# A change to a kernel

A Trainium2 kernel in Tile. Each change is traced through the code before it is run; then its result is given, and at the end why.

## The inputs

The reference program's inputs, by name, type and shape:

~~~text
L0_attn_a_x: float32 [4, 512, 128]
L0_attn_a_W: float32 [400, 128]
L0_attn_b_Wi: float32 [128, 128]
L0_attn_b_Wf: float32 [128, 128]
L0_attn_b_Wg: float32 [128, 128]
L0_attn_b_conv_i: float32 [128, 4]
L0_attn_b_conv_f: float32 [128, 4]
L0_attn_b_g_norm_weight: float32 [128]
L0_attn_b_Wo: float32 [128, 128]
L0_ffn_gate_w: float32 [8, 128]
L0_ffn_expert_bias: float32 [8]
L0_ffn_w1: float32 [8, 128, 352]
L0_ffn_w2: float32 [8, 352, 128]
L0_ffn_w3: float32 [8, 128, 352]
~~~

## The kernel

This version passes the check below.

~~~python
from contextlib import ExitStack
import concourse.bass as bass
import concourse.tile as tile
from concourse import mybir
from concourse.masks import make_identity
from concourse._compat import with_exitstack
FP = mybir.dt.float32
BF = mybir.dt.bfloat16
I32 = mybir.dt.int32
AF = mybir.ActivationFunctionType
ALU = mybir.AluOpType
AX = mybir.AxisListType
PSUM = bass.MemoryType.PSUM
P = 128
LN_EPS = 1e-5
ATT_EPS = 1e-7
RMS_EPS = 1e-5
NEG = -30000.0
LOW = -3.0e38
@with_exitstack
def kernel_body(
    ctx: ExitStack,
    tc: tile.TileContext,
    x: bass.AP,
    W: bass.AP,
    Wi: bass.AP,
    Wf: bass.AP,
    Wg: bass.AP,
    conv_i: bass.AP,
    conv_f: bass.AP,
    g_norm: bass.AP,
    Wo: bass.AP,
    gate_w: bass.AP,
    expert_bias: bass.AP,
    w1: bass.AP,
    w2: bass.AP,
    w3: bass.AP,
    out: bass.AP,
):
    nc = tc.nc
    B, T, C = x.shape
    NB = T // P
    NH = W.shape[0] - 3 * C
    HS = C // NH
    HV = HS + 1
    NG = NH // 4
    NE, _, HID = w1.shape
    CK = conv_i.shape[1]
    FCH = [(f, min(P, HID - f)) for f in range(0, HID, P)]
    assert T == 4 * P and C == P and HS == 8
    const = ctx.enter_context(tc.tile_pool(name="const", bufs=1))
    resid = ctx.enter_context(tc.tile_pool(name="resid", bufs=2 * B))
    lnp = ctx.enter_context(tc.tile_pool(name="ln", bufs=2))
    xs = []
    for b in range(B):
        xb = resid.tile([P, NB, C], FP, tag="x", name=f"x0_{b}")
        nc.sync.dma_start(out=xb, in_=x[b].rearrange("(n p) c -> p n c", p=P))
        xs.append(xb)
    wnat = const.tile([P, 2 * NG + 2, C], FP, tag="wnat", name="wnat")
    nc.vector.memset(wnat, 0.0)
    for qk in range(2):
        rows = W[qk * C : (qk + 1) * C, :].rearrange("(g j d) c -> j d g c", j=4, d=HS)
        for j in range(4):
            nc.scalar.dma_start(
                out=wnat[32 * j : 32 * j + HS, qk * NG : (qk + 1) * NG, :], in_=rows[j]
            )
    nc.scalar.dma_start(out=wnat[:, 2 * NG, :], in_=W[2 * C : 3 * C, :])
    nc.scalar.dma_start(out=wnat[:NH, 2 * NG + 1, :], in_=W[3 * C : 3 * C + NH, :])
    gnat = const.tile([NE, C], FP, tag="gnat", name="gnat")
    nc.scalar.dma_start(out=gnat, in_=gate_w)
    bias8 = const.tile([P, NE], FP, tag="bias8", name="bias8")
    nc.scalar.dma_start(out=bias8, in_=expert_bias.partition_broadcast(P))
    w1s = const.tile([P, NE, HID], FP, tag="w1s", name="w1s")
    w3s = const.tile([P, NE, HID], FP, tag="w3s", name="w3s")
    w2s = const.tile([P, NE, len(FCH), C], FP, tag="w2s", name="w2s")
    nc.sync.dma_start(out=w1s, in_=w1.rearrange("e c f -> c e f"))
    nc.sync.dma_start(out=w3s, in_=w3.rearrange("e c f -> c e f"))
    for k, (f0, fn) in enumerate(FCH):
        nc.sync.dma_start(
            out=w2s[:fn, :, k, :], in_=w2[:, f0 : f0 + fn, :].rearrange("e f c -> f e c")
        )
    hw = const.tile([P, 4, C], FP, tag="hw", name="hw")
    for k, w in enumerate((Wi, Wf, Wg, Wo)):
        nc.sync.dma_start(out=hw[:, k, :], in_=w)
    cw = const.tile([P, 2, CK], FP, tag="cw", name="cw")
    nc.sync.dma_start(out=cw[:, 0, :], in_=conv_i)
    nc.sync.dma_start(out=cw[:, 1, :], in_=conv_f)
    gn = const.tile([P, 1], FP, tag="gn", name="gn")
    nc.sync.dma_start(out=gn, in_=g_norm.unsqueeze(1))
    ident = const.tile([P, P], FP, tag="ident", name="ident")
    make_identity(nc, ident)
    ones = const.tile([P, P], FP, tag="ones", name="ones")
    nc.gpsimd.memset(ones, 1.0)
    upto = const.tile([P, P], FP, tag="upto", name="upto")
    nc.gpsimd.affine_select(
        out=upto, in_=ones, pattern=[[1, P]], compare_op=ALU.is_ge, fill=0.0,
        base=0, channel_multiplier=-1,
    )
    after = const.tile([P, P], FP, tag="after", name="after")
    nc.gpsimd.affine_select(
        out=after, in_=ones, pattern=[[-1, P]], compare_op=ALU.is_gt, fill=0.0,
        base=0, channel_multiplier=1,
    )
    negm = const.tile([P, P], FP, tag="negm", name="negm")
    nc.vector.tensor_scalar(negm, upto, -NEG, NEG, ALU.mult, ALU.add)
    negm4 = const.tile([P, 4, P], BF, tag="negm4", name="negm4")
    nc.vector.tensor_copy(negm4, negm.unsqueeze(1).to_broadcast([P, 4, P]))
    identb = const.tile([P, P], BF, tag="identb", name="identb")
    nc.vector.tensor_copy(identb, ident)
    eps = const.tile([P, 1], FP, tag="eps", name="eps")
    nc.vector.memset(eps, LN_EPS)
    reps = const.tile([P, 1], FP, tag="reps", name="reps")
    nc.vector.memset(reps, RMS_EPS)
    aeps = const.tile([P, 1], FP, tag="aeps", name="aeps")
    nc.vector.memset(aeps, ATT_EPS)
    eidx = const.tile([P, NE], FP, tag="eidx", name="eidx")
    for e in range(NE):
        nc.gpsimd.memset(eidx[:, e : e + 1], float(e - NE))
    def center(xb, ss, nm):
        sm = lnp.tile([P, NB], FP, tag="ln_sm", name=f"sm_{nm}")
        nc.vector.tensor_reduce(sm, xb, AX.X, ALU.add)
        nc.vector.tensor_scalar_mul(sm, sm, 1.0 / C)
        xc = lnp.tile([P, NB, C], FP, tag="ln_xc", name=f"xc_{nm}", bufs=B)
        nc.vector.tensor_tensor(
            xc, xb, sm.unsqueeze(2).to_broadcast([P, NB, C]), ALU.subtract
        )
        sq = lnp.tile([P, NB, C], FP, tag="ln_sq", name=f"sq_{nm}")
        nc.scalar.activation(sq, xc, AF.Square)
        nc.vector.tensor_reduce(ss, sq, AX.X, ALU.add)
        return xc
    def inv_std(ss, n, nm):
        nc.scalar.activation(ss, ss, AF.Sqrt, bias=eps, scale=1.0 / C)
        nc.vector.reciprocal(ss, ss)
    def scaled(xc, rs, nm):
        xn = lnp.tile([P, NB, C], FP, tag="ln_xn", name=f"xn_{nm}")
        nc.vector.tensor_tensor(
            xn, xc, rs.unsqueeze(2).to_broadcast([P, NB, C]), ALU.mult
        )
        return xn
    def transposed(pool, tag, dst, xn, nm):
        ps = pool.tile([P, NB, C], FP, tag=tag, name=f"ps_{nm}")
        for n in range(NB):
            nc.tensor.transpose(ps[:, n, :], xn[:, n, :], ident)
        nc.scalar.copy(dst, ps.rearrange("p n c -> p (n c)"))
    def attention():
        ctx_a = ExitStack()
        ap1 = ctx_a.enter_context(tc.tile_pool(name="a1", bufs=1))
        ap2 = ctx_a.enter_context(tc.tile_pool(name="a2", bufs=2))
        ap3 = ctx_a.enter_context(tc.tile_pool(name="a3", bufs=3))
        ps_m = ctx_a.enter_context(tc.tile_pool(name="pa_m", bufs=2, space=PSUM))
        ps_s = ctx_a.enter_context(tc.tile_pool(name="pa_s", bufs=2, space=PSUM))
        ps_o = ctx_a.enter_context(tc.tile_pool(name="pa_o", bufs=1, space=PSUM))
        wT = ap1.tile([P, 2 * NG + 2, P], FP, tag="wT", name="wT")
        for k0 in range(0, 2 * NG + 2, 4):
            kn = min(4, 2 * NG + 2 - k0)
            pw = ps_m.tile([P, 4, P], FP, tag="m", name=f"pw_{k0}")
            for k in range(kn):
                nc.tensor.transpose(pw[:, k, :], wnat[:, k0 + k, :], ident)
            nc.vector.tensor_copy(wT[:, k0 : k0 + kn, :], pw[:, :kn, :])
        od = ps_o.tile([P, T], FP, tag="od", name="od")
        oo = ps_o.tile([P, (NB - 1) * P], FP, tag="oo", name="oo")
        nc.vector.memset(od, 0.0)
        nc.vector.memset(oo, 0.0)
        ss = ap1.tile([P, B, NB], FP, tag="ss", name="ss_a")
        xcs = [center(xs[b], ss[:, b, :], f"a{b}") for b in range(B)]
        inv_std(ss, B * NB, "a")
        xnT = []
        pr = ps_m.tile([P, B * NB, NH], FP, tag="m", name="pr")
        for b in range(B):
            xn = scaled(xcs[b], ss[:, b, :], f"a{b}")
            t = ap1.tile([P, T], FP, tag=f"xnT{b}", name=f"xnT_{b}")
            transposed(ps_s, "s", t, xn, f"a{b}")
            xnT.append(t)
            for n in range(NB):
                nc.tensor.matmul(
                    pr[:, b * NB + n, :], t[:, n * P : (n + 1) * P],
                    wT[:, 2 * NG + 1, :NH], start=True, stop=True,
                )
        lg = ap1.tile([P, B * NB, NH], FP, tag="lg", name="lg")
        rneg = ap1.tile([P, B * NB, NH], FP, tag="rneg", name="rneg")
        nc.vector.tensor_scalar(lg, pr, 0.0, None, ALU.min)
        nc.vector.scalar_tensor_tensor(rneg, lg, 2.0, pr, ALU.mult, ALU.subtract)
        nc.scalar.activation(rneg, rneg, AF.Exp)
        nc.scalar.activation(rneg, rneg, AF.Ln, bias=ones[:, 0:1])
        nc.vector.tensor_tensor(lg, lg, rneg, ALU.subtract)
        pairs = [(i, j) for i in range(1, NB) for j in range(i)]
        def per_batch(b):
            v = ap2.tile([P, NB, NH, HV], FP, tag="v", name=f"v_{b}")
            o = ap2.tile([P, len(pairs), NH, HV], FP, tag="vo", name=f"vo_{b}")
            nc.gpsimd.memset(v[:, :, :, HS:HV], 1.0)
            pv = ps_m.tile([P, NB, C], FP, tag="m", name=f"pv_{b}")
            for n in range(NB):
                nc.tensor.matmul(
                    pv[:, n, :], xnT[b][:, n * P : (n + 1) * P], wT[:, 2 * NG, :],
                    start=True, stop=True,
                )
            nc.scalar.copy(
                v.rearrange("p n h w -> p (n h) w")[:, :, 0:HS],
                pv.rearrange("p n (h d) -> p (n h) d", d=HS),
            )
            pe = ps_m.tile([P, NB - 1 + len(pairs), NH], FP, tag="m", name=f"pe_{b}")
            for i in range(1, NB):
                nc.tensor.matmul(
                    pe[:, i - 1, :], upto, lg[:, b * NB + i, :], start=True, stop=True
                )
            for k, (i, j) in enumerate(pairs):
                for m in range(j, i):
                    nc.tensor.matmul(
                        pe[:, NB - 1 + k, :], after if m == j else ones,
                        lg[:, b * NB + m, :], start=(m == j), stop=(m == i - 1),
                    )
            ab = ap2.tile([P, NB - 1 + len(pairs), NH], FP, tag="ab", name=f"ab_{b}")
            nc.scalar.activation(ab, pe, AF.Exp)
            for k, (i, j) in enumerate(pairs):
                nc.gpsimd.tensor_tensor(
                    o[:, k, :, :], v[:, j, :, :],
                    ab[:, NB - 1 + k, :].unsqueeze(2).to_broadcast([P, NH, HV]), ALU.mult,
                )
            yb = ap2.tile([P, NB, NH, HV], FP, tag="yb", name=f"yb_{b}")
            return v, o, ab, yb
        def absolute(dst, src):
            nc.vector.tensor_scalar(
                dst.bitcast(I32), src.bitcast(I32), 0x7FFFFFFF, None, ALU.bitwise_and
            )
        SLOT = (0, 0, 2, 1)
        def front(b, g):
            qk = []
            for w in range(2):
                pq = ps_m.tile([P, T], FP, tag="m", name=f"pq_{b}_{g}_{w}")
                nc.tensor.matmul(pq, wT[:, w * NG + g, :], xnT[b], start=True, stop=True)
                t = ap3.tile([P, T], FP, tag=f"qk{w}", name=f"qk_{b}_{g}_{w}")
                if w == 0:
                    nc.scalar.copy(t, pq)
                else:
                    nc.vector.tensor_copy(t, pq)
                qk.append(t)
            qT, kT = qk
            ea = ap2.tile([P, 4, P], FP, tag="ea", name=f"ea_{b}_{g}")
            eb = ap2.tile([P, 4, NB - 1, P], FP, tag="eb", name=f"eb_{b}_{g}")
            for i in range(NB):
                lm = ap3.tile([P, 4, P], FP, tag="lm", name=f"lm_{b}_{g}_{i}")
                nc.gpsimd.tensor_tensor(
                    lm, upto.unsqueeze(1).to_broadcast([P, 4, P]),
                    lg[:, b * NB + i, 4 * g : 4 * g + 4].unsqueeze(2).to_broadcast([P, 4, P]),
                    ALU.mult,
                )
                pd = ps_m.tile([P, 4, P], FP, tag="m", name=f"pd_{b}_{g}_{i}")
                nc.tensor.matmul(pd, after, lm, start=True, stop=False)
                nc.tensor.matmul(pd, identb, negm4, start=False, stop=True)
                nc.scalar.activation(ea if i == 0 else eb[:, :, SLOT[i], :], pd, AF.Exp)
            pas, pbs = [], []
            for pp in range(2):
                sa = ps_s.tile([P, 2, T], FP, tag="s", name=f"sa_{b}_{g}_{pp}")
                for u in range(2):
                    r = slice(32 * (2 * pp + u), 32 * (2 * pp + u) + HS)
                    nc.tensor.matmul(sa[:, u, :], kT[r, 0:P], qT[r, :], start=True, stop=True)
                pa = ap2.tile([P, 2, T], FP, tag=f"pa{pp}", name=f"pa_{b}_{g}_{pp}")
                absolute(pa, sa)
                nc.scalar.activation(pa, pa, AF.Square, bias=aeps)
                nc.gpsimd.tensor_tensor(
                    pa[:, :, 0:P], pa[:, :, 0:P], ea[:, 2 * pp : 2 * pp + 2, :], ALU.mult
                )
                pas.append(pa)
                for u in range(2):
                    hh = 2 * pp + u
                    r = slice(32 * hh, 32 * hh + HS)
                    sb = ps_s.tile([P, 2, T], FP, tag="s", name=f"sb_{b}_{g}_{hh}")
                    for bank, c0, s, t0, t1 in (
                        (0, 0, 1, 2, 4), (0, 256, 1, 1, 2), (1, 0, 3, 3, 4), (1, 128, 2, 2, 4),
                    ):
                        nc.tensor.matmul(
                            sb[:, bank, c0 : c0 + (t1 - t0) * P], kT[r, s * P : (s + 1) * P],
                            qT[r, t0 * P : t1 * P], start=True, stop=True,
                        )
                    pb = ap2.tile([P, 2, 384], FP, tag=f"pb{hh}", name=f"pb_{b}_{g}_{hh}")
                    absolute(pb, sb[:, :, 0:384])
                    nc.scalar.activation(pb, pb, AF.Square, bias=aeps)
                    diag = pb.rearrange("p a c -> p (a c)")[:, 256:640]
                    nc.gpsimd.tensor_tensor(
                        diag, diag, eb[:, hh, :, :].rearrange("p i t -> p (i t)"), ALU.mult
                    )
                    pbs.append(pb.rearrange("p a c -> p (a c)"))
            return pas, pbs
        PCOL = {(1, 1): 256, (2, 1): 0, (3, 1): 128, (2, 2): 512, (3, 2): 640, (3, 3): 384}
        def back(b, g, v, o, ab, yb, pas, pbs):
            for hh in range(4):
                h = 4 * g + hh
                rows = slice(32 * hh, 32 * hh + HV)
                def p_of(i, j):
                    if j == 0:
                        return pas[hh // 2][:, hh % 2, i * P : (i + 1) * P]
                    return pbs[hh][:, PCOL[i, j] : PCOL[i, j] + P]
                for i in range(NB):
                    cols = slice(i * P, (i + 1) * P)
                    nc.tensor.matmul(
                        od[rows, cols], v[:, i, h, :], p_of(i, i), start=True, stop=True
                    )
                for i in range(1, NB):
                    cols = slice((i - 1) * P, i * P)
                    for j in range(i):
                        nc.tensor.matmul(
                            oo[rows, cols], o[:, pairs.index((i, j)), h, :], p_of(i, j),
                            start=(j == 0), stop=(j == i - 1),
                        )
            ods = ap2.tile([P, T], FP, tag="ods", name=f"ods_{b}_{g}")
            nc.scalar.copy(ods, od)
            oos = ap2.tile([P, (NB - 1) * P], FP, tag="oos", name=f"oos_{b}_{g}")
            nc.vector.tensor_copy(oos, oo)
            to = ps_m.tile([P, NB - 1, 4, 32], FP, tag="m", name=f"to_{b}_{g}")
            for i in range(NB - 1):
                nc.tensor.transpose(
                    to[:, i, :, :].rearrange("p h w -> p (h w)"),
                    oos[:, i * P : (i + 1) * P], ident,
                )
            yo = ap2.tile([P, NB - 1, 4, HV], FP, tag="yo", name=f"yo_{b}_{g}")
            nc.vector.tensor_tensor(
                yo, to[:, :, :, 0:HV],
                ab[:, 0 : NB - 1, 4 * g : 4 * g + 4].unsqueeze(3).to_broadcast(
                    [P, NB - 1, 4, HV]
                ),
                ALU.mult,
            )
            td = ps_m.tile([P, NB, 4, 32], FP, tag="m", name=f"td_{b}_{g}")
            for i in range(NB):
                nc.tensor.transpose(
                    td[:, i, :, :].rearrange("p h w -> p (h w)"),
                    ods[:, i * P : (i + 1) * P], ident,
                )
            hs = slice(4 * g, 4 * g + 4)
            nc.vector.tensor_copy(yb[:, 0, hs, :], td[:, 0, :, 0:HV])
            nc.vector.tensor_tensor(yb[:, 1:, hs, :], td[:, 1:, :, 0:HV], yo, ALU.add)
        def finish(b, yb):
            rc = ap2.tile([P, NB * NH], FP, tag="rc", name=f"rc_{b}")
            y = yb.rearrange("p n h w -> p (n h) w")
            nc.vector.reciprocal(rc, y[:, :, HS])
            ym = ap2.tile([P, NB * NH, HS], FP, tag="ym", name=f"ym_{b}")
            nc.vector.tensor_tensor(
                ym, y[:, :, 0:HS], rc.unsqueeze(2).to_broadcast([P, NB * NH, HS]), ALU.mult
            )
            xb = resid.tile([P, NB, C], FP, tag="x", name=f"x1_{b}")
            nc.vector.tensor_tensor(
                xb.rearrange("p n (h d) -> p (n h) d", d=HS),
                xs[b].rearrange("p n (h d) -> p (n h) d", d=HS), ym, ALU.add,
            )
            xs[b] = xb
        pending = None
        def flush():
            b, g, made, pa, pb = pending
            back(b, g, *made, pa, pb)
            if g == NG - 1:
                finish(b, made[-1])
        for b in range(B):
            made = per_batch(b)
            for g in range(NG):
                pa, pb = front(b, g)
                if pending is not None:
                    flush()
                pending = (b, g, made, pa, pb)
        flush()
        ctx_a.close()
    def ffn(gen, store):
        ctx_f = ExitStack()
        fp1 = ctx_f.enter_context(tc.tile_pool(name=f"f1_{gen}", bufs=1))
        fp2 = ctx_f.enter_context(tc.tile_pool(name=f"f2_{gen}", bufs=2))
        fp3 = ctx_f.enter_context(tc.tile_pool(name=f"f3_{gen}", bufs=3))
        ps_m = ctx_f.enter_context(tc.tile_pool(name=f"pf_m{gen}", bufs=2, space=PSUM))
        ps_a = ctx_f.enter_context(tc.tile_pool(name=f"pf_a{gen}", bufs=2, space=PSUM))
        ps_o = ctx_f.enter_context(tc.tile_pool(name=f"pf_o{gen}", bufs=2, space=PSUM))
        gT = fp1.tile([P, NE], FP, tag="gT", name=f"gT_{gen}")
        pg = ps_m.tile([P, NE], FP, tag="m", name=f"pg_{gen}")
        nc.tensor.transpose(pg, gnat, ident[:NE, :NE])
        nc.vector.tensor_copy(gT, pg)
        def prep(b):
            nm = f"{gen}_{b}"
            ss = fp2.tile([P, NB], FP, tag="ss", name=f"ss_{nm}")
            xc = center(xs[b], ss, nm)
            inv_std(ss, NB, nm)
            xn = scaled(xc, ss, nm)
            xnT = fp2.tile([P, T], FP, tag="xnT", name=f"xnT_{nm}")
            transposed(ps_m, "m", xnT, xn, nm)
            pl = ps_m.tile([P, NB, NE], FP, tag="m", name=f"pl_{nm}")
            for n in range(NB):
                nc.tensor.matmul(
                    pl[:, n, :], xnT[:, n * P : (n + 1) * P], gT, start=True, stop=True
                )
            def small(tag):
                return fp2.tile([P, NB, NE], FP, tag=tag, name=f"{tag}_{nm}")
            def col(tag):
                return fp2.tile([P, NB], FP, tag=tag, name=f"{tag}_{nm}")
            def wide(c):
                return c.unsqueeze(2).to_broadcast([P, NB, NE])
            sc, key, hot1, hot2, tmp = (small(t) for t in ("sc", "key", "hot1", "hot2", "tmp"))
            mx = col("mx")
            nc.vector.tensor_reduce(mx, pl, AX.X, ALU.max)
            nc.vector.tensor_tensor(sc, pl, wide(mx), ALU.subtract)
            nc.scalar.activation(sc, sc, AF.Exp)
            nc.vector.tensor_reduce(mx, sc, AX.X, ALU.add)
            nc.vector.reciprocal(mx, mx)
            nc.vector.tensor_tensor(sc, sc, wide(mx), ALU.mult)
            nc.vector.tensor_tensor(
                key, sc, bias8.unsqueeze(1).to_broadcast([P, NB, NE]), ALU.add
            )
            ids = eidx.unsqueeze(1).to_broadcast([P, NB, NE])
            best = col("best")
            for k, hot in enumerate((hot1, hot2)):
                if k:
                    nc.vector.scalar_tensor_tensor(key, hot1, LOW, key, ALU.mult, ALU.add)
                nc.vector.tensor_reduce(best, key, AX.X, ALU.max)
                nc.vector.tensor_tensor(tmp, key, wide(best), ALU.is_equal)
                nc.vector.tensor_tensor(tmp, tmp, ids, ALU.mult)
                nc.vector.tensor_reduce(best, tmp, AX.X, ALU.min)
                nc.vector.tensor_tensor(hot, wide(best), ids, ALU.is_equal)
            nc.vector.tensor_tensor(hot1, hot1, hot2, ALU.add)
            nc.vector.tensor_tensor(sc, sc, hot1, ALU.mult)
            xsT = fp2.tile([P, NE, T], FP, tag="xsT", name=f"xsT_{nm}")
            for n in range(NB):
                dg = fp2.tile([P, NE, P], FP, tag="dg", name=f"dg_{nm}_{n}")
                nc.gpsimd.tensor_tensor(
                    dg, ident.unsqueeze(1).to_broadcast([P, NE, P]),
                    sc[:, n, :].unsqueeze(2).to_broadcast([P, NE, P]), ALU.mult,
                )
                for q in range(0, NE, 4):
                    px = ps_m.tile([P, 4, P], FP, tag="m", name=f"px_{nm}_{n}_{q}")
                    nc.tensor.matmul(px, xn[:, n, :], dg[:, q : q + 4, :], start=True, stop=True)
                    nc.vector.tensor_copy(xsT[:, q : q + 4, n * P : (n + 1) * P], px)
            return xsT
        def experts(b, xsT):
            nm = f"{gen}_{b}"
            po = ps_o.tile([P, T], FP, tag="o", name=f"po_{nm}")
            last = NE * len(FCH) - 1
            waiting = []
            def second():
                u, e, k, fn, h = waiting.pop(0)
                nc.tensor.matmul(
                    po, w2s[:fn, e, k, :], h[:fn, :], start=(u == 0), stop=(u == last)
                )
            for e in range(NE):
                for k, (f0, fn) in enumerate(FCH):
                    u = e * len(FCH) + k
                    a1 = ps_a.tile([P, T], FP, tag="a1", name=f"a1_{nm}_{u}")
                    nc.tensor.matmul(
                        a1[:fn, :], w1s[:, e, f0 : f0 + fn], xsT[:, e, :], start=True, stop=True
                    )
                    a3 = ps_a.tile([P, T], FP, tag="a3", name=f"a3_{nm}_{u}")
                    nc.tensor.matmul(
                        a3[:fn, :], w3s[:, e, f0 : f0 + fn], xsT[:, e, :], start=True, stop=True
                    )
                    sl = fp3.tile([P, T], FP, tag="sl", name=f"sl_{nm}_{u}")
                    nc.scalar.activation(sl[:fn, :], a1[:fn, :], AF.Silu)
                    h = fp3.tile([P, T], FP, tag="h", name=f"h_{nm}_{u}")
                    nc.vector.tensor_tensor(h[:fn, :], sl[:fn, :], a3[:fn, :], ALU.mult)
                    waiting.append((u, e, k, fn, h))
                    if len(waiting) > 1:
                        second()
            second()
            ot = fp2.tile([P, T], FP, tag="ot", name=f"ot_{nm}")
            nc.scalar.copy(ot, po)
            pt = ps_m.tile([P, NB, C], FP, tag="m", name=f"pt_{nm}")
            for n in range(NB):
                nc.tensor.transpose(pt[:, n, :], ot[:, n * P : (n + 1) * P], ident)
            xb = resid.tile([P, NB, C], FP, tag="x", name=f"xf_{nm}")
            nc.vector.tensor_tensor(xb, xs[b], pt, ALU.add)
            xs[b] = xb
            if store:
                nc.sync.dma_start(out=out[b].rearrange("(n p) c -> p n c", p=P), in_=xb)
        ready = [prep(0)]
        for b in range(B):
            if b + 1 < B:
                ready.append(prep(b + 1))
            experts(b, ready[b])
        ctx_f.close()
    def hgrn():
        ctx_h = ExitStack()
        hp1 = ctx_h.enter_context(tc.tile_pool(name="h1", bufs=1))
        hp2 = ctx_h.enter_context(tc.tile_pool(name="h2", bufs=2))
        hpB = ctx_h.enter_context(tc.tile_pool(name="hB", bufs=B))
        ps_t = ctx_h.enter_context(tc.tile_pool(name="ph_t", bufs=2, space=PSUM))
        ps_p = ctx_h.enter_context(tc.tile_pool(name="ph_p", bufs=3, space=PSUM))
        ps_y = ctx_h.enter_context(tc.tile_pool(name="ph_y", bufs=1, space=PSUM))
        ss = hp1.tile([P, B, NB], FP, tag="ss", name="ss_h")
        xcs = [center(xs[b], ss[:, b, :], f"h{b}") for b in range(B)]
        inv_std(ss, B * NB, "h")
        pss = ps_y.tile([P, B, NB], FP, tag="pss", name="pss")
        gated = []
        for b in range(B):
            xn = scaled(xcs[b], ss[:, b, :], f"h{b}")
            xnT = hp2.tile([P, T], FP, tag="xnT", name=f"xnT_h{b}")
            transposed(ps_t, "t", xnT, xn, f"h{b}")
            acc = []
            for w in range(2):
                pp = ps_p.tile([P, T], FP, tag="p", name=f"pp_{b}_{w}")
                nc.tensor.matmul(pp, hw[:, w, :], xnT, start=True, stop=True)
                raw = hp2.tile([P, CK - 1 + T], FP, tag=f"raw{w}", name=f"raw_{b}_{w}")
                nc.gpsimd.memset(raw[:, 0 : CK - 1], 0.0)
                nc.scalar.copy(raw[:, CK - 1 :], pp)
                a = hp2.tile([P, T], FP, tag=f"acc{w}", name=f"acc_{b}_{w}")
                nc.vector.tensor_scalar(a, raw[:, 0:T], cw[:, w, 0:1], None, ALU.mult)
                for k in range(1, CK):
                    nc.vector.scalar_tensor_tensor(
                        a, raw[:, k : k + T], cw[:, w, k : k + 1], a, ALU.mult, ALU.add
                    )
                acc.append(a)
            pg = ps_p.tile([P, T], FP, tag="p", name=f"pg_{b}")
            nc.tensor.matmul(pg, hw[:, 2, :], xnT, start=True, stop=True)
            def full(tag):
                return hp2.tile([P, T], FP, tag=tag, name=f"{tag}_{b}")
            fg, si, sg, om, o, o2 = (full(t) for t in ("fg", "si", "sg", "om", "o", "o2"))
            nc.scalar.activation(fg, acc[1], AF.Sigmoid)
            nc.scalar.activation(si, acc[0], AF.Sigmoid)
            nc.scalar.activation(sg, pg, AF.Sigmoid)
            nc.gpsimd.tensor_scalar(om, fg, -1.0, 1.0, ALU.mult, ALU.add)
            nc.gpsimd.tensor_tensor(si, si, acc[0], ALU.mult)
            nc.gpsimd.tensor_tensor(si, si, om, ALU.mult)
            nc.vector.tensor_tensor_scan(o, fg, si, 0.0, ALU.mult, ALU.add)
            nc.scalar.activation(o2, o, AF.Square)
            for n in range(NB):
                nc.tensor.matmul(
                    pss[:, b, n : n + 1], o2[:, n * P : (n + 1) * P], ones[:, 0:1],
                    start=True, stop=True,
                )
            nc.vector.tensor_tensor(sg, sg, pg, ALU.mult)
            og = hpB.tile([P, T], FP, tag="og", name=f"og_{b}")
            nc.vector.scalar_tensor_tensor(og, o, gn, sg, ALU.mult, ALU.mult)
            gated.append(og)
        rr = hp1.tile([P, B, NB], FP, tag="rr", name="rr")
        nc.scalar.activation(rr, pss, AF.Sqrt, bias=reps, scale=1.0 / C)
        nc.vector.reciprocal(rr, rr)
        for b in range(B):
            py = ps_t.tile([P, NB, C], FP, tag="t", name=f"py_{b}")
            for n in range(NB):
                nc.tensor.matmul(
                    py[:, n, :], gated[b][:, n * P : (n + 1) * P], hw[:, 3, :],
                    start=True, stop=True,
                )
            ym = hp2.tile([P, NB, C], FP, tag="ym", name=f"ymh_{b}")
            nc.vector.tensor_tensor(
                ym, py, rr[:, b, :].unsqueeze(2).to_broadcast([P, NB, C]), ALU.mult
            )
            xb = resid.tile([P, NB, C], FP, tag="x", name=f"xh_{b}")
            nc.vector.tensor_tensor(xb, xs[b], ym, ALU.add)
            xs[b] = xb
        ctx_h.close()
    attention()
    ffn(1, False)
    hgrn()
    ffn(2, True)
_INS = [
    "L0_attn_a_x", "L0_attn_a_W", "L0_attn_b_Wi", "L0_attn_b_Wf", "L0_attn_b_Wg",
    "L0_attn_b_conv_i", "L0_attn_b_conv_f", "L0_attn_b_g_norm_weight", "L0_attn_b_Wo",
    "L0_ffn_gate_w", "L0_ffn_expert_bias", "L0_ffn_w1", "L0_ffn_w2", "L0_ffn_w3",
]
_OUTS = [((4, 512, 128), "float32")]
def kernel(**inputs):
    import numpy as _np
    import concourse.bacc as _bacc
    import concourse.tile as _tile
    from concourse import mybir as _mybir
    from concourse.bass_utils import run_bass_kernel_spmd as _run
    nc = _bacc.Bacc("TRN2", target_bir_lowering=False, num_devices=1)
    arrays, args = {}, []
    for name in _INS:
        a = _np.ascontiguousarray(inputs[name])
        arrays[f"in_{name}_dram"] = a
        args.append(nc.dram_tensor(f"in_{name}_dram", a.shape, _mybir.dt.from_np(a.dtype), kind="ExternalInput").ap())
    for i, (shape, dtype) in enumerate(_OUTS):
        dt = _mybir.dt.from_np(_np.dtype(dtype))
        args.append(nc.dram_tensor(f"out_{i}_dram", shape, dt, kind="ExternalOutput").ap())
    with _tile.TileContext(nc) as tc:
        kernel_body(tc, *args)
    r = _run(nc, [arrays], core_ids=[0])
    got = tuple(r.results[0][f"out_{i}_dram"] for i in range(len(_OUTS)))
    return got[0]
~~~

## The check

Each version is built for the chip and then run in the instruction-level simulator with its race detector on. The run must end, and the outputs must be finite and agree with the reference within bounds. A version can fail by a data race, a semaphore race, a deadlock, NaN or inf, wrong values, a read of memory that it has not written, or a refusal by the build. The simulator fills memory that was never written with NaN and refuses most reads of bytes that still belong to an earlier tile. Tile gives a tile its slot at its first write; tiles of one tag take their slots in the order in which the code first writes them, while other ready work may be reordered; a deadlock over slots is found when the kernel is built. The race detector takes semaphore waits and drains, with what follows from them, as order. Queue order serves between TensorE's matmuls and transposes, except in the row-tile case below; on another engine it does not order a compute instruction's write after an earlier compute instruction's read, whatever the distance. It also counts as data races, when nothing orders them, two engines on one PSUM bank and 32-partition quadrant, reads included; two matmuls from different row tiles of one tiling mode into one bank and quadrant; and two Pool instructions in which different Q7 cores both read or both write the same 16 partitions, the cores being counted from each operand's start partition. A wait on an engine's compute instruction covers its earlier compute instructions. Most reads of SBUF or PSUM bytes last written under another tensor's name are refused, padding included.

## Change 1, to the kernel above

~~~diff
--- before.py
+++ after.py
@@ -56,16 +56,11 @@
         xb = resid.tile([P, NB, C], FP, tag="x", name=f"x0_{b}")
         nc.sync.dma_start(out=xb, in_=x[b].rearrange("(n p) c -> p n c", p=P))
         xs.append(xb)
-    wnat = const.tile([P, 2 * NG + 2, C], FP, tag="wnat", name="wnat")
-    nc.vector.memset(wnat, 0.0)
-    for qk in range(2):
-        rows = W[qk * C : (qk + 1) * C, :].rearrange("(g j d) c -> j d g c", j=4, d=HS)
-        for j in range(4):
-            nc.scalar.dma_start(
-                out=wnat[32 * j : 32 * j + HS, qk * NG : (qk + 1) * NG, :], in_=rows[j]
-            )
-    nc.scalar.dma_start(out=wnat[:, 2 * NG, :], in_=W[2 * C : 3 * C, :])
-    nc.scalar.dma_start(out=wnat[:NH, 2 * NG + 1, :], in_=W[3 * C : 3 * C + NH, :])
+    wnat = const.tile([P, 4, C], FP, tag="wnat", name="wnat")
+    nc.scalar.dma_start(
+        out=wnat[:, 0:3, :], in_=W[0 : 3 * C, :].rearrange("(k p) c -> p k c", p=P)
+    )
+    nc.scalar.dma_start(out=wnat[:NH, 3, :], in_=W[3 * C : 3 * C + NH, :])
     gnat = const.tile([NE, C], FP, tag="gnat", name="gnat")
     nc.scalar.dma_start(out=gnat, in_=gate_w)
     bias8 = const.tile([P, NE], FP, tag="bias8", name="bias8")
@@ -150,13 +145,17 @@
         ps_m = ctx_a.enter_context(tc.tile_pool(name="pa_m", bufs=2, space=PSUM))
         ps_s = ctx_a.enter_context(tc.tile_pool(name="pa_s", bufs=2, space=PSUM))
         ps_o = ctx_a.enter_context(tc.tile_pool(name="pa_o", bufs=1, space=PSUM))
-        wT = ap1.tile([P, 2 * NG + 2, P], FP, tag="wT", name="wT")
-        for k0 in range(0, 2 * NG + 2, 4):
-            kn = min(4, 2 * NG + 2 - k0)
-            pw = ps_m.tile([P, 4, P], FP, tag="m", name=f"pw_{k0}")
-            for k in range(kn):
-                nc.tensor.transpose(pw[:, k, :], wnat[:, k0 + k, :], ident)
-            nc.vector.tensor_copy(wT[:, k0 : k0 + kn, :], pw[:, :kn, :])
+        wT = ap1.tile([P, 4, P], FP, tag="wT", name="wT")
+        pw = ps_m.tile([P, 4, P], FP, tag="m", name="pw")
+        for k in range(3):
+            nc.tensor.transpose(pw[:, k, :], wnat[:, k, :], ident)
+        nc.tensor.transpose(pw[:, 3, :NH], wnat[:NH, 3, :], ident[:NH, :NH])
+        nc.vector.tensor_copy(wT[:, 0:3, :], pw[:, 0:3, :])
+        nc.vector.tensor_copy(wT[:, 3, :NH], pw[:, 3, :NH])
+        hsel = ap1.tile([P, NG], FP, tag="hsel", name="hsel")
+        nc.vector.tensor_reduce(
+            hsel, ident.rearrange("p (j g d) -> p g j d", g=NG, d=HS), AX.XY, ALU.add
+        )
         od = ps_o.tile([P, T], FP, tag="od", name="od")
         oo = ps_o.tile([P, (NB - 1) * P], FP, tag="oo", name="oo")
         nc.vector.memset(od, 0.0)
@@ -174,7 +173,7 @@
             for n in range(NB):
                 nc.tensor.matmul(
                     pr[:, b * NB + n, :], t[:, n * P : (n + 1) * P],
-                    wT[:, 2 * NG + 1, :NH], start=True, stop=True,
+                    wT[:, 3, :NH], start=True, stop=True,
                 )
         lg = ap1.tile([P, B * NB, NH], FP, tag="lg", name="lg")
         rneg = ap1.tile([P, B * NB, NH], FP, tag="rneg", name="rneg")
@@ -185,13 +184,22 @@
         nc.vector.tensor_tensor(lg, lg, rneg, ALU.subtract)
         pairs = [(i, j) for i in range(1, NB) for j in range(i)]
         def per_batch(b):
+            pq = ps_m.tile([P, T], FP, tag="m", name=f"pq_{b}")
+            nc.tensor.matmul(pq, wT[:, 0, :], xnT[b], start=True, stop=True)
+            qT = ap2.tile([P, T], FP, tag="qT", name=f"qT_{b}")
+            nc.scalar.copy(qT, pq)
+            pk = ps_m.tile([P, T], FP, tag="m", name=f"pk_{b}")
+            nc.tensor.matmul(pk, wT[:, 1, :], xnT[b], start=True, stop=True)
+            kT = ap2.tile([P, NG, T], FP, tag="kT", name=f"kT_{b}")
+            for g in range(NG):
+                nc.vector.tensor_scalar(kT[:, g, :], pk, hsel[:, g : g + 1], None, ALU.mult)
             v = ap2.tile([P, NB, NH, HV], FP, tag="v", name=f"v_{b}")
             o = ap2.tile([P, len(pairs), NH, HV], FP, tag="vo", name=f"vo_{b}")
             nc.gpsimd.memset(v[:, :, :, HS:HV], 1.0)
             pv = ps_m.tile([P, NB, C], FP, tag="m", name=f"pv_{b}")
             for n in range(NB):
                 nc.tensor.matmul(
-                    pv[:, n, :], xnT[b][:, n * P : (n + 1) * P], wT[:, 2 * NG, :],
+                    pv[:, n, :], xnT[b][:, n * P : (n + 1) * P], wT[:, 2, :],
                     start=True, stop=True,
                 )
             nc.scalar.copy(
@@ -217,118 +225,105 @@
                     ab[:, NB - 1 + k, :].unsqueeze(2).to_broadcast([P, NH, HV]), ALU.mult,
                 )
             yb = ap2.tile([P, NB, NH, HV], FP, tag="yb", name=f"yb_{b}")
-            return v, o, ab, yb
+            return qT, kT, v, o, ab, yb
         def absolute(dst, src):
             nc.vector.tensor_scalar(
                 dst.bitcast(I32), src.bitcast(I32), 0x7FFFFFFF, None, ALU.bitwise_and
             )
-        SLOT = (0, 0, 2, 1)
-        def front(b, g):
-            qk = []
-            for w in range(2):
-                pq = ps_m.tile([P, T], FP, tag="m", name=f"pq_{b}_{g}_{w}")
-                nc.tensor.matmul(pq, wT[:, w * NG + g, :], xnT[b], start=True, stop=True)
-                t = ap3.tile([P, T], FP, tag=f"qk{w}", name=f"qk_{b}_{g}_{w}")
-                if w == 0:
-                    nc.scalar.copy(t, pq)
+        ROUND = (
+            ((0, 0, 4),),
+            ((1, 1, 3), (3, 3, 1)),
+            ((2, 2, 2),),
+        )
+        AT = {(t, 0): (0, t * P) for t in range(NB)}
+        AT.update({(1, 1): (1, 0), (2, 1): (1, P), (3, 1): (1, 2 * P), (3, 3): (1, 3 * P)})
+        AT.update({(2, 2): (2, 0), (3, 2): (2, P)})
+        def decay(b, g, i, dec):
+            lm = ap3.tile([P, 4, P], FP, tag="lm", name=f"lm_{b}_{g}_{i}")
+            nc.gpsimd.tensor_tensor(
+                lm, upto.unsqueeze(1).to_broadcast([P, 4, P]),
+                lg[:, b * NB + i, g::NG].unsqueeze(2).to_broadcast([P, 4, P]), ALU.mult,
+            )
+            pd = ps_m.tile([P, 4, P], FP, tag="m", name=f"pd_{b}_{g}_{i}")
+            nc.tensor.matmul(pd, after, lm, start=True, stop=False)
+            nc.tensor.matmul(pd, identb, negm4, start=False, stop=True)
+            nc.scalar.activation(dec[:, i, :, :], pd, AF.Exp)
+        def scores(b, g, qT, kT, rnd, pair, dec):
+            heads = range(4) if rnd == 2 else range(2 * pair, 2 * pair + 2)
+            n = 2 if rnd == 2 else 4
+            sp = ps_s.tile([P, 2, T], FP, tag="s", name=f"s_{b}_{g}_{rnd}_{pair}")
+            for s, t0, tn in ROUND[rnd]:
+                c0 = AT[t0, s][1]
+                for hh in heads:
+                    r = slice(32 * hh, 32 * hh + 32)
+                    c = c0 + (hh // 2) * 2 * P if rnd == 2 else c0
+                    nc.tensor.matmul(
+                        sp[:, hh % 2, c : c + tn * P], kT[r, g, s * P : (s + 1) * P],
+                        qT[r, t0 * P : (t0 + tn) * P], start=True, stop=True,
+                    )
+            pa = ap2.tile([P, 2, T], FP, tag=f"p{rnd}{pair}", name=f"p_{b}_{g}_{rnd}_{pair}")
+            absolute(pa, sp)
+            nc.scalar.activation(pa, pa, AF.Square, bias=aeps)
+            for i, j in ((0, 0), (1, 1), (3, 3), (2, 2)):
+                at, c = AT[i, j]
+                if at != rnd:
+                    continue
+                if rnd == 2:
+                    d = pa.rearrange("p u (w n c) -> p w u n c", w=2, c=P)[:, :, :, 0, :]
+                    e = dec[:, i, :, :].rearrange("p (w u) c -> p w u c", w=2)
+                    for w in range(2):
+                        nc.gpsimd.tensor_tensor(d[:, w], d[:, w], e[:, w], ALU.mult)
                 else:
-                    nc.vector.tensor_copy(t, pq)
-                qk.append(t)
-            qT, kT = qk
-            ea = ap2.tile([P, 4, P], FP, tag="ea", name=f"ea_{b}_{g}")
-            eb = ap2.tile([P, 4, NB - 1, P], FP, tag="eb", name=f"eb_{b}_{g}")
-            for i in range(NB):
-                lm = ap3.tile([P, 4, P], FP, tag="lm", name=f"lm_{b}_{g}_{i}")
-                nc.gpsimd.tensor_tensor(
-                    lm, upto.unsqueeze(1).to_broadcast([P, 4, P]),
-                    lg[:, b * NB + i, 4 * g : 4 * g + 4].unsqueeze(2).to_broadcast([P, 4, P]),
-                    ALU.mult,
-                )
-                pd = ps_m.tile([P, 4, P], FP, tag="m", name=f"pd_{b}_{g}_{i}")
-                nc.tensor.matmul(pd, after, lm, start=True, stop=False)
-                nc.tensor.matmul(pd, identb, negm4, start=False, stop=True)
-                nc.scalar.activation(ea if i == 0 else eb[:, :, SLOT[i], :], pd, AF.Exp)
-            pas, pbs = [], []
-            for pp in range(2):
-                sa = ps_s.tile([P, 2, T], FP, tag="s", name=f"sa_{b}_{g}_{pp}")
-                for u in range(2):
-                    r = slice(32 * (2 * pp + u), 32 * (2 * pp + u) + HS)
-                    nc.tensor.matmul(sa[:, u, :], kT[r, 0:P], qT[r, :], start=True, stop=True)
-                pa = ap2.tile([P, 2, T], FP, tag=f"pa{pp}", name=f"pa_{b}_{g}_{pp}")
-                absolute(pa, sa)
-                nc.scalar.activation(pa, pa, AF.Square, bias=aeps)
-                nc.gpsimd.tensor_tensor(
-                    pa[:, :, 0:P], pa[:, :, 0:P], ea[:, 2 * pp : 2 * pp + 2, :], ALU.mult
-                )
-                pas.append(pa)
-                for u in range(2):
-                    hh = 2 * pp + u
-                    r = slice(32 * hh, 32 * hh + HS)
-                    sb = ps_s.tile([P, 2, T], FP, tag="s", name=f"sb_{b}_{g}_{hh}")
-                    for bank, c0, s, t0, t1 in (
-                        (0, 0, 1, 2, 4), (0, 256, 1, 1, 2), (1, 0, 3, 3, 4), (1, 128, 2, 2, 4),
-                    ):
+                    d = pa[:, :, c : c + P]
+                    nc.gpsimd.tensor_tensor(
+                        d, d, dec[:, i, 2 * pair : 2 * pair + 2, :], ALU.mult
+                    )
+            return pa
+        def values(g, v, o, tiles, jobs):
+            for i, j in jobs:
+                rnd, c = AT[i, j]
+                for hh in range(4):
+                    h = NG * hh + g
+                    rows = slice(32 * hh, 32 * hh + HV)
+                    if rnd == 2:
+                        p = tiles[2, 0][:, hh % 2, c + (hh // 2) * 2 * P :][:, :P]
+                    else:
+                        p = tiles[rnd, hh // 2][:, hh % 2, c : c + P]
+                    if i == j:
                         nc.tensor.matmul(
-                            sb[:, bank, c0 : c0 + (t1 - t0) * P], kT[r, s * P : (s + 1) * P],
-                            qT[r, t0 * P : t1 * P], start=True, stop=True,
+                            od[rows, i * P : (i + 1) * P], v[:, i, h, :], p,
+                            start=True, stop=True,
                         )
-                    pb = ap2.tile([P, 2, 384], FP, tag=f"pb{hh}", name=f"pb_{b}_{g}_{hh}")
-                    absolute(pb, sb[:, :, 0:384])
-                    nc.scalar.activation(pb, pb, AF.Square, bias=aeps)
-                    diag = pb.rearrange("p a c -> p (a c)")[:, 256:640]
-                    nc.gpsimd.tensor_tensor(
-                        diag, diag, eb[:, hh, :, :].rearrange("p i t -> p (i t)"), ALU.mult
-                    )
-                    pbs.append(pb.rearrange("p a c -> p (a c)"))
-            return pas, pbs
-        PCOL = {(1, 1): 256, (2, 1): 0, (3, 1): 128, (2, 2): 512, (3, 2): 640, (3, 3): 384}
-        def back(b, g, v, o, ab, yb, pas, pbs):
-            for hh in range(4):
-                h = 4 * g + hh
-                rows = slice(32 * hh, 32 * hh + HV)
-                def p_of(i, j):
-                    if j == 0:
-                        return pas[hh // 2][:, hh % 2, i * P : (i + 1) * P]
-                    return pbs[hh][:, PCOL[i, j] : PCOL[i, j] + P]
-                for i in range(NB):
-                    cols = slice(i * P, (i + 1) * P)
-                    nc.tensor.matmul(
-                        od[rows, cols], v[:, i, h, :], p_of(i, i), start=True, stop=True
-                    )
-                for i in range(1, NB):
-                    cols = slice((i - 1) * P, i * P)
-                    for j in range(i):
+                    else:
                         nc.tensor.matmul(
-                            oo[rows, cols], o[:, pairs.index((i, j)), h, :], p_of(i, j),
+                            oo[rows, (i - 1) * P : i * P], o[:, pairs.index((i, j)), h, :], p,
                             start=(j == 0), stop=(j == i - 1),
                         )
+        def outputs(b, g, ab, yb):
+            oos = ap2.tile([P, (NB - 1) * P], FP, tag="oos", name=f"oos_{b}_{g}")
+            nc.vector.tensor_copy(oos, oo)
             ods = ap2.tile([P, T], FP, tag="ods", name=f"ods_{b}_{g}")
             nc.scalar.copy(ods, od)
-            oos = ap2.tile([P, (NB - 1) * P], FP, tag="oos", name=f"oos_{b}_{g}")
-            nc.vector.tensor_copy(oos, oo)
             to = ps_m.tile([P, NB - 1, 4, 32], FP, tag="m", name=f"to_{b}_{g}")
             for i in range(NB - 1):
                 nc.tensor.transpose(
                     to[:, i, :, :].rearrange("p h w -> p (h w)"),
                     oos[:, i * P : (i + 1) * P], ident,
                 )
-            yo = ap2.tile([P, NB - 1, 4, HV], FP, tag="yo", name=f"yo_{b}_{g}")
-            nc.vector.tensor_tensor(
-                yo, to[:, :, :, 0:HV],
-                ab[:, 0 : NB - 1, 4 * g : 4 * g + 4].unsqueeze(3).to_broadcast(
-                    [P, NB - 1, 4, HV]
-                ),
-                ALU.mult,
-            )
             td = ps_m.tile([P, NB, 4, 32], FP, tag="m", name=f"td_{b}_{g}")
             for i in range(NB):
                 nc.tensor.transpose(
                     td[:, i, :, :].rearrange("p h w -> p (h w)"),
                     ods[:, i * P : (i + 1) * P], ident,
                 )
-            hs = slice(4 * g, 4 * g + 4)
-            nc.vector.tensor_copy(yb[:, 0, hs, :], td[:, 0, :, 0:HV])
-            nc.vector.tensor_tensor(yb[:, 1:, hs, :], td[:, 1:, :, 0:HV], yo, ALU.add)
+            yo = ap2.tile([P, NB - 1, 4, HV], FP, tag="yo", name=f"yo_{b}_{g}")
+            nc.vector.tensor_tensor(
+                yo, to[:, :, :, 0:HV],
+                ab[:, 0 : NB - 1, g::NG].unsqueeze(3).to_broadcast([P, NB - 1, 4, HV]),
+                ALU.mult,
+            )
+            nc.vector.tensor_copy(yb[:, 0, g::NG, :], td[:, 0, :, 0:HV])
+            nc.vector.tensor_tensor(yb[:, 1:, g::NG, :], td[:, 1:, :, 0:HV], yo, ALU.add)
         def finish(b, yb):
             rc = ap2.tile([P, NB * NH], FP, tag="rc", name=f"rc_{b}")
             y = yb.rearrange("p n h w -> p (n h) w")
@@ -343,20 +338,47 @@
                 xs[b].rearrange("p n (h d) -> p (n h) d", d=HS), ym, ALU.add,
             )
             xs[b] = xb
-        pending = None
-        def flush():
-            b, g, made, pa, pb = pending
-            back(b, g, *made, pa, pb)
-            if g == NG - 1:
-                finish(b, made[-1])
-        for b in range(B):
-            made = per_batch(b)
-            for g in range(NG):
-                pa, pb = front(b, g)
-                if pending is not None:
-                    flush()
-                pending = (b, g, made, pa, pb)
-        flush()
+        steps = [(b, g) for b in range(B) for g in range(NG)]
+        made = per_batch(0)
+        prev = None
+        with tc.manual_schedule():
+            for n in range(len(steps) + 1):
+                cur = None
+                if n < len(steps):
+                    b, g = steps[n]
+                    if g == 0 and b:
+                        made = nxt
+                    cur = (b, g, made, {}, ap2.tile([P, NB, 4, P], FP, tag="dec", name=f"dec_{b}_{g}"))
+                def score(rnd, pair):
+                    if cur is not None:
+                        b, g, m, tiles, dec = cur
+                        tiles[rnd, pair] = scores(b, g, m[0], m[1], rnd, pair, dec)
+                def dcy(i):
+                    if cur is not None:
+                        decay(cur[0], cur[1], i, cur[4])
+                def vals(*jobs):
+                    if prev is not None:
+                        values(prev[1], prev[2][2], prev[2][3], prev[3], jobs)
+                dcy(0)
+                score(0, 0)
+                score(0, 1)
+                dcy(1)
+                vals((0, 0), (1, 0))
+                dcy(3)
+                score(1, 0)
+                vals((2, 0), (2, 1), (1, 1))
+                score(1, 1)
+                vals((3, 0), (3, 1), (3, 2))
+                dcy(2)
+                score(2, 0)
+                vals((3, 3), (2, 2))
+                if cur is not None and cur[1] == NG - 1 and cur[0] + 1 < B:
+                    nxt = per_batch(cur[0] + 1)
+                if prev is not None:
+                    outputs(prev[0], prev[1], prev[2][4], prev[2][5])
+                    if prev[1] == NG - 1:
+                        finish(prev[0], prev[2][5])
+                prev = cur
         ctx_a.close()
     def ffn(gen, store):
         ctx_f = ExitStack()
~~~

### Trace

1. Hunks in order.
- H1: `wnat` becomes `[P,4,C]`; the memset goes; two DMAs fill `[:,0:3,:]` and `[:NH,3,:]`.
- H2: `wT` becomes `[P,4,P]`; one `pw` (tag "m"); new `hsel [P,NG]`.
- H3, H4: weight slots 3 and 2; `per_batch` gains `pq`, `pk` (tag "m"), `qT`, `kT [P,NG,T]`.
- H5: `front`/`back` become `decay`, `scores`, `values`, `outputs`; tags `p00,p01,p10,p11,p20`; score tiles `sp` in tag "s"; heads indexed `g::NG`.
- H6: new driver under `tc.manual_schedule()`, with `vals` of the previous step interleaved.

2. Constants. C=128, HS=8, NH=16, NG=4, HV=9, NB=4, T=512, B=4.

3. H1/H2: are unwritten bytes read once the memset is gone? Transposes read `wnat[:, k, :]` for k=0..2, all filled by the first DMA, and `wnat[:NH, 3, :]`, filled by the second. `pw[:, 3, :NH]` is written on 128 partitions by 16 columns; the copies read `pw[:, 0:3, :]` and `pw[:, 3, :NH]`. The `pr` matmul reads `wT[:, 3, :NH]` only. Every read has its writer. `pw` is 4×128×4 = 2048 bytes, one bank.

4. `hsel`. Column index = 32j + 8g + d, so `hsel[p,g]` = 1 when (p mod 32)//8 = g. Channel p belongs to head p//8 = 4·(p//32) + g = `NG * hh + g`. `g::NG` gives heads g, g+4, g+8, g+12 for hh = 0..3, the same map in `lg`, `ab`, `yb` and `values`. A contraction over `slice(32*hh, 32*hh+32)` with masked `kT` keeps only head 4hh+g. The mapping agrees everywhere.

5. `kT` writes. VectorE reads `pk` from PSUM, one tensor input, with an SBUF pointer scalar: legal. `qT` is copied by ScalarE from `pq`, another tile and so another bank.

6. Score matmuls: do two row tiles meet in one bank? `sp` is `[P,2,512]` fp32, two banks, bank = `hh % 2`. K = 32, so row tile = hh; the output covers all four quadrants.
- Round 0, pair 0: hh0 to bank 0, hh1 to bank 1, columns 0:512. Pair 1: hh2, hh3 in another tile.
- Round 1, pair 0: (1,1,3) gives c=0, 384 columns; (3,3,1) gives c=384, 128 columns. Bank 0 receives only hh0, bank 1 only hh1. One row tile per bank.
- Round 2: `heads = range(4) if rnd == 2`, ROUND[2] = (2,2,2), c0=0, `c = c0 + (hh // 2) * 2 * P`:
 hh0: rows 0:32, bank 0, columns 0:256.
 hh1: rows 32:64, bank 1, columns 0:256.
 hh2: rows 64:96, bank 0, columns 256:512.
 hh3: rows 96:128, bank 1, columns 256:512.

Bank 0 takes writes from row tiles 0 and 2, bank 1 from row tiles 1 and 3, all with the same K=32, M=128 shape, hence one tiling mode.

7. Does anything order hh0 before hh2? The Trainium skill, "PSUM — Partial Sum Buffer", states that different row tiles may not access one bank at the same time, that software must synchronise them, and that disjoint columns still collide. The four matmuls `nc.tensor.matmul(sp[:, hh % 2, c : c + tn * P], kT[r, g, ...], qT[r, ...])` are issued back to back. Tile gives two TensorE instructions queue order only, and the check does not accept queue order across row tiles. Operand waits (`kT`, `qT`, slot release) are met at hh0 or earlier; hh2 reads nothing that depends on hh0's completion. No drain lies between them. In the passing code each `sb` held a single head and `sa[:, u, :]` gave each head its own bank, which is why it had no such pair. This is a data race at `score(2, 0)` of trip n=0 (b=0, g=0), on every schedule.

8. Accumulation in `oo`: can one group's `start=True` clear another's bits? `oo` is 384×4 = 1536 bytes, one bank; head hh writes quadrant hh (9 partitions). Order per quadrant: (1,0) start and stop; (2,0) start, (2,1) add; (3,0) start, (3,1), (3,2) add. Each group ends before the next starts; (1,1) writes `od`, another bank. All `values` matmuls have K=128, one row tile, with different column tiles. The sums are intact.

9. Reads in `values`. AT gives (2,1)→(1,128), (3,1)→(1,256), (3,3)→(1,384), matching query blocks 1,2,3 at columns 0,128,256 and block 3 at 384. Round 2: (3,2), hh=3 reads `[:,1,128+256:][:, :128]` = columns 384:512, query block 3 of hh3. The decay in round 2: `d[:, w]` is `[p,u,c]` at w·256, n=0; `e[:, w]` index (w u) = 2w+u = hh. Consistent. `dec[:, i]` is written before use: dcy(0) before round 0, dcy(1) and dcy(3) before round 1, dcy(2) before round 2. All 512 columns of both banks of `sp` are written before `absolute(pa, sp)`.

10. Slots. Each `p..` tag has 2 slots: trip n writes one while `vals` reads trip n−1's; trip n+1 reuses n−1's after those readers, issued earlier. `qT`, `kT`, `v`, `vo`, `ab`: batch b+1 is made at trip (b,3), and batch b−1's last readers were at trip (b,0) or earlier. `yb` of b+1 is first written in `outputs` at trip (b+1,1), after `finish(b−1)` at trip (b,0). Tag "m": each tile's readers follow before the tile after next, for example `to`, `td`, then `yo` reading `to`. No cycle shows. `od`/`oo` are copied in `outputs` before the next trip's `vals` overwrite them, a cross-engine dependency that Tile tracks.

11. Space. PSUM: m 2 + s 4 + od, oo 2 = 8 banks, unchanged. SBUF changes per partition in KiB: removed wnat/wT 6, qk 12, ea 4, eb 12, pa 16, pb 24 = 74; added qT 4, kT 16, dec 16, p tiles 40 = 76. Growth is about 2 KiB; the total is not formed here.

12. `tc.manual_schedule()`. Its implementation is not printed. The verdict does not rest on it; program order puts the four round-2 matmuls adjacent.

13. Weighing. Values, slots and written bytes hold up. A build refusal over `manual_schedule`, `AX.XY` or space is possible but not supported by printed lines. The row-tile conflict of steps 6 and 7, hh0 with hh2 in bank 0 and hh1 with hh3 in bank 1, is certain and is met in the first trip. The version is expected to fail with a PSUM data race.

Verdict before the run: it fails with a data race (chance of passing: 7 in 100).

### Result

The version failed with a data race.

~~~text
PsumBankConflict: PSUM bank conflict (core 0): PE WRITE(s_0_0_2_0_360) and the earlier PE WRITE(s_0_0_2_0_360) both use PSUM bank 2, partitions 0-31, and nothing orders them: the earlier instruction is PE instruction #80 and engine PE is only synchronized with PE instructions through #76. PSUM collision: two Tensor Engine matmuls from different row tiles (stationary operands at SBUF partitions 0 and 64, tiling mode 32x128) write the same PSUM bank quadrant (partitions 0-127 and 0-127) without ordering. The PE array runs different row tiles of one tiling mode concurrently; on trn2 this is NRT error 1004 (PSUM_COLLISION) at 4 or more fp32 columns per matmul and silently wrong sums at 1-2 columns.
Prior Instruction I-361 :  PE Matmult out=[dt.float32@s_0_0_2_0_360_set:[[1024, 128], [1, 256]]] in=[dt.float32@qT_0_258_set+256:[[512, 32], [1, 256]], dt.float32@kT_0_262_set+256:[[2048, 32], [1, 128]]] start_tensor_calc=True stop_tensor_calc=True tile_size=(32, 128) tile_position=(0, 0) 
Current Instruction I-363 :  PE Matmult out=[dt.float32@s_0_0_2_0_360_set+256:[[1024, 128], [1, 256]]] in=[dt.float32@qT_0_258_set+33024:[[512, 32], [1, 256]], dt.float32@kT_0_262_set+131328:[[2048, 32], [1, 128]]] start_tensor_calc=True stop_tensor_calc=True tile_size=(32, 128) tile_position=(64, 0) 
~~~

## Trying a fix

Steps 6 and 7 found this fault. In `s_0_0_2_0_360`, prior I-361 is hh0, tile position (0, 0), columns 0:256; current I-363 is hh2, tile position (64, 0), offset 256. Both are in bank 2; PE is synchronized only through #76, before #80. Each head needs its own bank.

~~~diff
--- before.py
+++ after.py
@@ -250,5 +250,5 @@
             nc.scalar.activation(dec[:, i, :, :], pd, AF.Exp)
         def scores(b, g, qT, kT, rnd, pair, dec):
-            heads = range(4) if rnd == 2 else range(2 * pair, 2 * pair + 2)
+            heads = range(2 * pair, 2 * pair + 2)
             n = 2 if rnd == 2 else 4
             sp = ps_s.tile([P, 2, T], FP, tag="s", name=f"s_{b}_{g}_{rnd}_{pair}")
@@ -257,11 +257,10 @@
                 for hh in heads:
                     r = slice(32 * hh, 32 * hh + 32)
-                    c = c0 + (hh // 2) * 2 * P if rnd == 2 else c0
                     nc.tensor.matmul(
-                        sp[:, hh % 2, c : c + tn * P], kT[r, g, s * P : (s + 1) * P],
+                        sp[:, hh % 2, c0 : c0 + tn * P], kT[r, g, s * P : (s + 1) * P],
                         qT[r, t0 * P : (t0 + tn) * P], start=True, stop=True,
                     )
-            pa = ap2.tile([P, 2, T], FP, tag=f"p{rnd}{pair}", name=f"p_{b}_{g}_{rnd}_{pair}")
-            absolute(pa, sp)
+            pa = ap2.tile([P, 2, n * P], FP, tag=f"p{rnd}{pair}", name=f"p_{b}_{g}_{rnd}_{pair}")
+            absolute(pa, sp[:, :, 0 : n * P])
             nc.scalar.activation(pa, pa, AF.Square, bias=aeps)
             for i, j in ((0, 0), (1, 1), (3, 3), (2, 2)):
@@ -269,14 +268,8 @@
                 if at != rnd:
                     continue
-                if rnd == 2:
-                    d = pa.rearrange("p u (w n c) -> p w u n c", w=2, c=P)[:, :, :, 0, :]
-                    e = dec[:, i, :, :].rearrange("p (w u) c -> p w u c", w=2)
-                    for w in range(2):
-                        nc.gpsimd.tensor_tensor(d[:, w], d[:, w], e[:, w], ALU.mult)
-                else:
-                    d = pa[:, :, c : c + P]
-                    nc.gpsimd.tensor_tensor(
-                        d, d, dec[:, i, 2 * pair : 2 * pair + 2, :], ALU.mult
-                    )
+                d = pa[:, :, c : c + P]
+                nc.gpsimd.tensor_tensor(
+                    d, d, dec[:, i, 2 * pair : 2 * pair + 2, :], ALU.mult
+                )
             return pa
         def values(g, v, o, tiles, jobs):
@@ -286,8 +279,5 @@
                     h = NG * hh + g
                     rows = slice(32 * hh, 32 * hh + HV)
-                    if rnd == 2:
-                        p = tiles[2, 0][:, hh % 2, c + (hh // 2) * 2 * P :][:, :P]
-                    else:
-                        p = tiles[rnd, hh // 2][:, hh % 2, c : c + P]
+                    p = tiles[rnd, hh // 2][:, hh % 2, c : c + P]
                     if i == j:
                         nc.tensor.matmul(
@@ -372,4 +362,5 @@
                 dcy(2)
                 score(2, 0)
+                score(2, 1)
                 vals((3, 3), (2, 2))
                 if cur is not None and cur[1] == NG - 1 and cur[0] + 1 < B:
~~~

Round 2 now uses one `sp` tile per head pair, so every bank has one row tile; reuse of a slot waits for `absolute`. Only the written 256 columns per bank are read. Two half-width `p2` tags take the 8 KiB that `p20` took, and PSUM stays at 8 banks. Six score tiles per trip instead of five keep their readers in program order. A hidden fault under `tc.manual_schedule()` is the main remaining risk. Chance of passing: 86 in 100.

The patched version passed the check.

The pass confirms the repair in the simulator; no chip ran it. It cures the fault: hh2 and hh3 have their own tile, so they need no order after hh0 and hh1. "Each head needs its own bank" is too strong: a wait between the row tiles would also serve. Given up is the four-head round 2 tile: `absolute` and `AF.Square` now run there once per pair. The narrower `pa` was not tested alone.

## Why change 1 failed

The deciding rule is in the Trainium skill, "PSUM — Partial Sum Buffer": different row tiles may not write one bank at once, and software must order them. The error message gives error 1004 from 4 fp32 columns, so a run on a chip would be expected to end with that error (none was made). Before the change, `sa[:, u, :]` gave each head a bank and each `sb` held one head.

The trace in hindsight. Steps 6 and 7 decided it and hold: they named hh0 and hh2 in one bank at `score(2, 0)` of b=0, g=0. The hh1/hh3 pair in the second bank is not reported, since the run stopped earlier; the repair removes it too. Step 12 left the unprinted `tc.manual_schedule()` open without resting the verdict on it, and step 11 left the SBUF total open. The failing version was built and simulated, and the patched version passed, which settles the doubts over `manual_schedule`, `AX.XY` and space.

To carry over. When a change packs matmuls with K below 128 and operand slices from different start partitions into one PSUM tile, list bank and row tile for each matmul. Two row tiles of one tiling mode in one bank and quadrant can collide even on disjoint columns unless a wait or a drain orders them.
